# A change to a kernel

A Trainium2 kernel in Tile for eight cores. Each change is traced through the code before it is run; then its result is given, and at the end why.

## The reference

~~~python
import numpy as np
import jax
import jax.numpy as jnp
def _softmax(x, axis=-1):
    return jax.nn.softmax(x, axis=axis)
def _gelu(x):
    return jax.nn.gelu(x, approximate=True)
def _silu(x):
    return jax.nn.silu(x)
def _sigmoid(x):
    return jax.nn.sigmoid(x)
def _layernorm(x, axis=-1, eps=1e-05):
    m = jnp.mean(x, axis=axis, keepdims=True)
    v = jnp.var(x, axis=axis, keepdims=True)
    return (x - m) / jnp.sqrt(v + eps)
def _scatter_add(tgt, idx, src, axis=0):
    return tgt.at[idx].add(src)
def _segment_sum(src, seg, n):
    return jax.ops.segment_sum(src, seg, n)
kernel_name = 'mk_seq_postln_d1_jaxref_r8_450cb3'
def setup_float32(seed: int=0):
    np.random.seed(seed)
    _w = jnp.asarray
    def _L0_attn_setup():
        import jax, jax.numpy as jnp
        import numpy as np
        import math
        EMBED_DIM = 128
        NUM_HEADS = 16
        HEAD_DIM = EMBED_DIM // NUM_HEADS
        key = jax.random.key(0)
        ks = jax.random.split(key, 5)
        B, S, D = (2, 256, EMBED_DIM)
        s = 1.0 / math.sqrt(D)
        x = jax.random.normal(ks[0], (B, S, D), dtype=jnp.float32)
        W_qkv = jax.random.normal(ks[1], (3 * D, D), dtype=jnp.float32) * s
        b_qkv = jax.random.normal(ks[2], (3 * D,), dtype=jnp.float32) * 0.01
        W_out = jax.random.normal(ks[3], (D, D), dtype=jnp.float32) * s
        b_out = jax.random.normal(ks[4], (D,), dtype=jnp.float32) * 0.01
        return {'x': x, 'W_qkv': W_qkv, 'b_qkv': b_qkv, 'W_out': W_out, 'b_out': b_out}
    _L0_attn_in = _L0_attn_setup()
    def _L0_ffn_setup():
        import jax, jax.numpy as jnp
        import numpy as np
        TOP_K = 8
        key = jax.random.key(0)
        ks = jax.random.split(key, 6)
        B, S, D, F, E = (2, 128, 128, 64, 64)
        x = jax.random.normal(ks[0], (B, S, D), dtype=jnp.float32)
        centroids = jax.random.normal(ks[1], (E, D), dtype=jnp.float32) * 0.05
        expert_biases = jnp.zeros((E,), dtype=jnp.float32)
        Ws_up = jax.random.normal(ks[2], (D, F), dtype=jnp.float32) / np.sqrt(D)
        Ws_down = jax.random.normal(ks[3], (F, D), dtype=jnp.float32) / np.sqrt(F)
        W_up = jax.random.normal(ks[4], (E, D, F), dtype=jnp.float32) / np.sqrt(D)
        W_down = jax.random.normal(ks[5], (E, F, D), dtype=jnp.float32) / np.sqrt(F)
        return {'x': x, 'centroids': centroids, 'expert_biases': expert_biases, 'Ws_up': Ws_up, 'Ws_down': Ws_down, 'W_up': W_up, 'W_down': W_down}
    _L0_ffn_in = _L0_ffn_setup()
    _d = {'L0_attn_x': _L0_attn_in['x'], 'L0_attn_W_qkv': _L0_attn_in['W_qkv'], 'L0_attn_b_qkv': _L0_attn_in['b_qkv'], 'L0_attn_W_out': _L0_attn_in['W_out'], 'L0_attn_b_out': _L0_attn_in['b_out'], 'L0_ffn_centroids': _L0_ffn_in['centroids'], 'L0_ffn_expert_biases': _L0_ffn_in['expert_biases'], 'L0_ffn_Ws_up': _L0_ffn_in['Ws_up'], 'L0_ffn_Ws_down': _L0_ffn_in['Ws_down'], 'L0_ffn_W_up': _L0_ffn_in['W_up'], 'L0_ffn_W_down': _L0_ffn_in['W_down']}
    _x0 = _d['L0_attn_x']
    _d['L0_attn_x'] = jax.random.normal(jax.random.fold_in(jax.random.key(0), 1), (4, 1024, 128), dtype=_x0.dtype)
    del _x0
    return _d
def reference_float32(L0_attn_x, L0_attn_W_qkv, L0_attn_b_qkv, L0_attn_W_out, L0_attn_b_out, L0_ffn_centroids, L0_ffn_expert_biases, L0_ffn_Ws_up, L0_ffn_Ws_down, L0_ffn_W_up, L0_ffn_W_down):
    def _L0_attn_ref(x, W_qkv, b_qkv, W_out, b_out):
        import jax, jax.numpy as jnp
        import numpy as np
        import math
        EMBED_DIM = 128
        NUM_HEADS = 16
        HEAD_DIM = EMBED_DIM // NUM_HEADS
        B, S, D = x.shape
        H, Hd = (NUM_HEADS, HEAD_DIM)
        slopes = jnp.power(2.0, 8.0 * jnp.arange(0, -H, -1, dtype=jnp.float32) / H)
        qkv = x @ W_qkv.T + b_qkv
        qkv = qkv.reshape(B, S, 3, H, Hd).transpose(2, 0, 3, 1, 4)
        q, k, v = (qkv[0], qkv[1], qkv[2])
        scores = jnp.einsum('bhqd,bhkd->bhqk', q, k) / math.sqrt(Hd)
        pos = jnp.arange(S)
        rel = jnp.abs(pos[None, :] - pos[:, None]).astype(jnp.float32)
        bias = -slopes[:, None, None] * rel
        probs = jax.nn.softmax(scores + bias[None], axis=-1)
        out = jnp.einsum('bhqk,bhkd->bhqd', probs, v)
        out = out.transpose(0, 2, 1, 3).reshape(B, S, D)
        return out @ W_out.T + b_out
    def _L0_ffn_ref(x, centroids, expert_biases, Ws_up, Ws_down, W_up, W_down):
        import jax, jax.numpy as jnp
        import numpy as np
        TOP_K = 8
        B, S, D = x.shape
        E = centroids.shape[0]
        T = B * S
        xf = x.reshape(T, D)
        shared = jax.nn.silu(xf @ Ws_up) @ Ws_down
        aff = xf @ centroids.T
        biased = aff + expert_biases
        _, idx = jax.lax.top_k(biased, TOP_K)
        sel = jnp.take_along_axis(aff, idx, axis=1)
        w = jax.nn.sigmoid(sel)
        w = w / (jnp.sum(w, axis=-1, keepdims=True) + 1e-08)
        cw = jnp.zeros((T, E), dtype=x.dtype).at[jnp.arange(T)[:, None], idx].add(w)
        h = jax.nn.silu(jnp.einsum('td,edf->etf', xf, W_up))
        y = jnp.einsum('etf,efd->etd', h, W_down)
        routed = jnp.einsum('etd,te->td', y, cw)
        return (shared + routed).reshape(B, S, D)
    x = L0_attn_x
    x = _layernorm(x + _L0_attn_ref(x, L0_attn_W_qkv, L0_attn_b_qkv, L0_attn_W_out, L0_attn_b_out), axis=-1)
    x = _layernorm(x + _L0_ffn_ref(x, L0_ffn_centroids, L0_ffn_expert_biases, L0_ffn_Ws_up, L0_ffn_Ws_down, L0_ffn_W_up, L0_ffn_W_down), axis=-1)
    return x
_drawn_inputs = setup_float32
def setup_float32(seed=0):
    import zlib
    import numpy as np
    out = dict(_drawn_inputs(seed))
    spreads = {'L0_ffn_expert_biases': (0.0, 0.1)}
    factors = {}
    for name, (base, spread) in spreads.items():
        noise = np.random.default_rng([zlib.crc32(name.encode()), seed]).standard_normal(out[name].shape)
        drawn = base * np.exp(spread * noise) if base else spread * noise
        out[name] = jnp.asarray(drawn.astype(out[name].dtype))
    for name, factor in factors.items():
        out[name] = (out[name] * factor).astype(out[name].dtype)
    return out
def setup_inputs():
    return {k: jnp.asarray(v).astype(jnp.bfloat16) for k, v in setup_float32(0).items()}
def reference(**inputs):
    out = reference_float32(**{k: v.astype(jnp.float32) for k, v in inputs.items()})
    return jax.tree.map(lambda v: v.astype(jnp.bfloat16), out)
~~~

## The kernel

This version passes the check below. Parts that the changes do not touch are left out, as marked.

~~~python
from collections import deque
from itertools import chain
import numpy as np
import ml_dtypes
import concourse.bass as bass
import concourse.tile as tile
from concourse import mybir
from concourse.masks import make_identity
BF = mybir.dt.bfloat16
F32 = mybir.dt.float32
ACTF = mybir.ActivationFunctionType
ALU = mybir.AluOpType
AX = mybir.AxisListType
ET = mybir.EngineType
S = 1024
H = 16
E = 64
NQ = 512
GROUPS = [(0, 256), (256, 128), (384, 128)]
NA = 384
MOE_ORDER = {ET.PE, ET.Activation, ET.DVE}
KD = 9
KF = 32
RT8 = float(np.sqrt(8.0))
SHIFT = 40.0
SMAX = 96.0
RDEN_HI = float(np.exp(8.0 + SHIFT))
DEN_HI = float(np.exp(80.0))
DIST = [(SMAX + 8.0 + 24.0) * 2.0 ** (0.5 * h) for h in range(H)]
NB = 6
TORD = (3, 2, 1, 0)
def input_shard_spec():
    return {"L0_attn_x": (("core_a", "core_b"), None, None)}
def _bf(a):
    return np.asarray(a, dtype=np.float32).astype(ml_dtypes.bfloat16)
# ... lines 36 to 85 left out
    units, cur, used = [], [], 0
# ... lines 87 to 99 left out
def kernel(tc, ins, outs):
# ... lines 101 to 110 left out
    slope_d = nc.inline_tensor(
        np.concatenate([np.tile(slopes[None, :], (128, 1)), ((rows >= 0) & (rows < KD)).astype(np.float32)], axis=1), name="slope_tab"
# ... lines 113 to 116 left out
    cw_d = [nc.dram_tensor(f"cw_scratch{g}", [2, 32, n], BF) for g, (_, n) in enumerate(GROUPS[:-1])]
# ... lines 118 to 123 left out
    ):
        def st(shape, dt, name):
            return cst.tile(shape, dt, name=name)
# ... lines 127 to 129 left out
        idb = st([128, 128], BF, "idb")
# ... lines 131 to 139 left out
        ebias = st([128, E], BF, "ebias")
        wsu = st([128, 64], BF, "wsu")
        wsd = st([64, 128], BF, "wsd")
        wu = st([128, E, 64], BF, "wu")
        wd = st([128, 32, 128], BF, "wd")
# ... lines 145 to 181 left out
        attT2 = st([128, 1, 128], BF, "attT2")
# ... lines 183 to 194 left out
        pf = st([128, 128], F32, "pf")
        cvec = st([128, 3, 4], F32, "cvec")
        xT = st([128, S], BF, "xT")
        qT = st([128, 2, 4, NQ], BF, "qT")
        kT = st([128, 4, S], BF, "kT")
        wvo = st([128, 2, 128], BF, "wvo")
        x1 = st([128, 4, 128], F32, "x1")
        x1T = st([128, NQ], F32, "x1T")
        x1b = st([128, NQ], BF, "x1b")
        cwT = st([64, NQ], BF, "cwT")
        res = st([128, 4, 128], BF, "res")
        sel = st([64, E, 64], BF, "sel")
        cenT = st([128, 64], F32, "cenT")
        biasb = st([128, 128], F32, "biasb")
        cwb = [st([128, 32, n], BF, f"cwb{g}") for g, (_, n) in enumerate(GROUPS[:-1])]
        at = [st([128, n // 128, H, 8], BF, f"at{g}") for g, (_, n) in enumerate(GROUPS)]
        osb_all = st([128, 4, NQ], F32, "osb")
        osb = [osb_all[:, :, c0:c0 + n] for c0, n in GROUPS]
        def s_tile(name):
            return psS.tile([128, 2, 512], F32, name=name, tag="S")
        sus = []
        for g, (c0, n) in enumerate(GROUPS):
# ... lines 217 to 224 left out
        for i, (g, t, us, _, _) in enumerate(sus):
            for hh in range(2):
                if us[hh] is not None:
                    lastu[(g, t, hh)] = i
        def scores(i):
            g, t, us, _, _ = sus[i]
            tiles = []
            work = [[], []]
            for hh in range(2):
                if us[hh] is None:
                    tiles.append(None)
                    continue
                sp = s_tile("sp")
                tiles.append(sp)
                for kb, a, b, kind, off in us[hh][0]:
                    for e in range(2):
                        work[hh].append((sp[:, e, off:off + b - a], 32 * (2 * hh + e), kb, a, b, kind))
            for j in range(0, max(len(w) for w in work), 2):
                for hh in range(2):
                    for o, r0, kb, a, b, kind in work[hh][j:j + 2]:
                        kk = KD if kind == "d" else KF
                        nc.tensor.matmul(
                            o, lhsT=kT[r0:r0 + kk, t, kb * 128:(kb + 1) * 128],
                            rhs=qT[r0:r0 + kk, 1 if kind == "m" else 0, t, a:b],
                            start=True, stop=True,
                        )
            return tiles
        def exps(i, tiles):
            g, t, us, _, _ = sus[i]
            ps = []
            for hh in range(2):
                if us[hh] is None:
                    ps.append(None)
                    continue
                unit, used = us[hh]
                p = wk.tile([128, 2, 512], BF, name="p", tag="p", bufs=8)
                nc.scalar.activation(p[:, :, 0:used], tiles[hh][:, :, 0:used], ACTF.Exp, scale=float(1.0 / RT8))
                ps.append(p)
            return ps
        def masks(i, ps):
            g, t, us, _, _ = sus[i]
            for hh in range(2):
                if us[hh] is None:
                    continue
                hp = 4 * t + 2 * hh
                p = ps[hh]
                for kb, a, b, kind, off in us[hh][0]:
                    if kind == "d":
                        m0 = a - 128 * kb
                        nc.vector.tensor_mul(
                            p[:, :, off:off + b - a], p[:, :, off:off + b - a], mask[:, hp:hp + 2, m0:m0 + b - a]
                        )
        def exact_attention():
            dist = wk.tile([128, 1920], F32, name="dist", tag="dist", bufs=1)
            nc.sync.dma_start(out=dist[:], in_=dist_d[:, :])
            slope = wk.tile([128, H + 4], F32, name="slope", tag="slope", bufs=1)
            nc.sync.dma_start(out=slope[:], in_=slope_d[:, :])
            osx = wk.tile([32, H, 128], F32, name="osx", tag="osx", bufs=1)
            with tc.For_i(0, 4) as jj:
                with tc.For_i(0, 4) as t, tc.For_i(0, 4) as gi:
                    qm = wk.tile([128, 128], BF, name="xqm", tag="xqm", bufs=1)
# ... lines 286 to 289 left out
                    vt = wk.tile([128, 8, 32], BF, name="xvt", tag="xvt", bufs=1)
# ... lines 291 to 297 left out
                    sb = wk.tile([128, 2, 512], F32, name="xsb", tag="xsb", bufs=1)
# ... lines 299 to 302 left out
                    mx = wk.tile([128, 1], F32, name="xmx", tag="xmx")
                    nc.vector.tensor_reduce(mx[:], sb[:].rearrange("p a n -> p (a n)"), axis=AX.X, op=ALU.max)
                    nc.vector.tensor_scalar(mx[:], mx[:], -1.0 / RT8, None, op0=ALU.mult)
                    p = wk.tile([128, 2, 512], BF, name="p", tag="p", bufs=8)
                    nc.scalar.activation(p[:], sb[:], ACTF.Exp, bias=mx[:], scale=1.0 / RT8)
                    tp = psS.tile([128, 8, 128], BF, name="xtp", tag="S")
# ... lines 309 to 311 left out
                    p2 = wk.tile([128, 8, 128], BF, name="p", tag="p", bufs=8)
                    nc.vector.tensor_copy(p2[:], tp[:])
                    o = psO.tile([32, 128], F32, name="xo", tag="O")
# ... lines 315 to 319 left out
                for e in range(4):
                    nc.vector.tensor_copy(
                        osb_all[32 * e:32 * e + 32, :, bass.ds(jj * 128, 128)],
                        osx[:].rearrange("p (t g) q -> p t g q", g=4)[:, :, e, :],
                    )
            norm_t(0, 2, 4)
            for g in range(len(GROUPS) - 1):
                for _ in fill_post(g):
                    pass
            norm_t(2, 1, 4)
            for _ in pre_post(2):
                pass
        def norm_out(dn, j0, nt):
            stats = wk.tile([128, nt, 6], F32, name="stats2", tag="stats2")
            mv = wk.tile([128, nt, 2], F32, name="mv2", tag="mv2")
            for j in range(nt):
                nc.vector.bn_stats(stats[:, j, :], dn[:, j, :])
                nc.vector.bn_aggr(mv[:, j, :], stats[:, j, :])
            rstd = rstd_of(mv, nt)
            yield
            for j in range(nt):
                nc.vector.tensor_scalar(
                    res[:, j0 + j, :], dn[:, j, :], mv[:, j, 0:1], rstd[:, j:j + 1], op0=ALU.subtract, op1=ALU.mult
                )
        lastg = len(GROUPS) - 1
        mu = [(g, u) for g, (_, n) in enumerate(GROUPS) for u in range(n // 32)]
        dn_a = [None]
        dn_b = {}
        def shared(g0, c0, n, shs=None):
            sh = s_tile("sh")[0:64, 0, 0:n]
            nc.tensor.matmul(sh, lhsT=wsu[:], rhs=x1b[:, c0:c0 + n], start=True, stop=True)
            if shs is None:
                shs = wk.tile([64, n], BF, name=f"shs{g0}", tag=f"shs{g0}", bufs=1)
            nc.scalar.activation(shs[:], sh, ACTF.Silu)
            return shs
        def up(k, hs=None):
# ... lines 356 to 365 left out
            if hs is None:
                hs = wk.tile([128, npu, n], BF, name="hs", tag="hs", bufs=5)
# ... lines 368 to 383 left out
        def gate(k, hs, gs=None, bv=None):
            g, u = mu[k]
            c0, n = GROUPS[g]
            npu = 1024 // n
            if gs is None:
                gs = wk.tile([128, npu, n], BF, name="gs", tag="gs", bufs=4)
            if g < len(cwb):
                nc.vector.tensor_mul(gs[:], hs[:], cwb[g][:, u * npu:(u + 1) * npu, :])
            else:
                nc.vector.tensor_mul(gs[:], hs[:], bv)
            return gs
        def down(k, gs):
# ... lines 396 to 398 left out
            for i in range(npu):
                pr = u * npu + i
                if c0 < NA:
                    nc.tensor.matmul(
                        dn_a[0][:, c0:c0 + n], lhsT=wd[:, pr, :], rhs=gs[:, i, :], start=False, stop=(pr == 31),
                        skip_group_check=True,
                    )
                else:
                    nc.tensor.matmul(
                        dn_b[0][:, 0, :], lhsT=gs[:, i, :], rhs=wd[:, pr, :], start=False, stop=(pr == 31),
                        skip_group_check=True,
                    )
        oacc = {}
        def pvs(i, ps):
            g, t, us, fst, lst = sus[i]
            c0, n = GROUPS[g]
            if fst:
                oacc["turn"] ^= 1
# ... lines 417 to 446 left out
        with tc.manual_schedule(engines={ET.PE, ET.Activation, ET.DVE}):
            nc.scalar.activation(warm[:], warm[:], ACTF.Exp)
            wu0 = s_tile("wu0")
            def warm_up(k):
                for _ in range(k):
                    nc.tensor.matmul(wu0[:, 0, :], lhsT=zero[:, 0:128], rhs=zero[:], start=True, stop=True)
            warm_up(6)
            wT = psM.tile([128, 3, 128], BF, name="wT", tag="M")
# ... lines 455 to 463 left out
            for half in range(2):
# ... lines 465 to 474 left out
                if half == 0:
# ... lines 476 to 485 left out
                    k0 = psM.tile([128, 512], F32, name="k0", tag="M")
                    q0 = psO.tile([128, 512], F32, name="q0", tag="O")
# ... lines 488 to 495 left out
            def evac_k(t, ps, c0, a, b):
                nc.vector.scalar_tensor_tensor(
                    kT[:, t, c0 + a:c0 + b], ps[:, a:b], cvec[:, 0, t:t + 1], tabs[:, c0 + a:c0 + b], op0=ALU.add, op1=ALU.add
                )
            def proj_k(t, c0, ps):
                nc.tensor.matmul(ps, lhsT=wpad[:, 1, t, :], rhs=xT[:, c0:c0 + 512], start=True, stop=True)
                evac_k(t, ps, c0, 0, 512)
            def evac_q(t, ps, w, a, b):
                nc.vector.scalar_tensor_tensor(
                    qT[:, w, t, a:b], ps[:, a:b], cvec[:, 1 + w, t:t + 1], tabs[:, S + a:S + b],
                    op0=ALU.add, op1=ALU.add if w == 0 else ALU.subtract,
                )
            def evac_v(half, ps):
                nc.vector.tensor_copy(
                    vaug[:, half * 4:half * 4 + 4, :, 0:8], ps.rearrange("p (b h m) -> p b h m", b=4, m=8)
                )
            def proj_v(half, ps, late=False):
                for j in range(4):
                    kb = half * 4 + j
                    nc.tensor.matmul(
                        ps[:, j * 128:(j + 1) * 128], lhsT=xT[:, kb * 128:(kb + 1) * 128], rhs=wvo[:, 0, :], start=True, stop=True
                    )
                if not late:
                    evac_v(half, ps)
# ... lines 520 to 524 left out
            m1 = psM.tile([128, 512], F32, name="m1", tag="M")
# ... lines 526 to 529 left out
            def fill_setup():
                def k_step(t, c0):
                    ps = psM.tile([128, 512], F32, name="f", tag="M")
                    nc.tensor.matmul(ps[:], lhsT=wpad[:, 1, t, :], rhs=xT[:, c0:c0 + 512], start=True, stop=True)
                    yield
                    evac_k(t, ps[:], c0, 0, 512)
                    yield
                def q_step(t):
                    ps = psM.tile([128, 512], F32, name="f", tag="M")
                    nc.tensor.matmul(ps[:], lhsT=wpad[:, 0, t, :], rhs=xT[:, 0:512], start=True, stop=True)
                    yield
                    for w in range(2):
                        evac_q(t, ps[:], w, 0, 512)
                    yield
                def v_step():
                    ps = psM.tile([128, 512], F32, name="f", tag="M")
                    proj_v(1, ps[:], True)
                    yield
                    evac_v(1, ps[:])
                    yield
# ... lines 550 to 562 left out
                ps = psM.tile([128, 256], BF, name="f", tag="M")
# ... lines 564 to 568 left out
                bvr = wk.tile([128, 128], BF, name="bvr", tag="bvr")
                nc.vector.tensor_copy(bvr[:], bvc[:].broadcast_to([128, 128]))
                yield
                ps = psM.tile([128, 128], F32, name="f", tag="M")
# ... lines 573 to 577 left out
            def guard():
                onesb = tabs[:, S + NQ:].rearrange("p (t h) -> p t h", t=2)
                top = wk.tile([NB, 4], F32, name="gtop", tag="gtop")
                for i, sq in enumerate((sqq, sqk[:, :, 0:512], sqk[:, :, 512:1024])):
                    ps = psM.tile([NB, 512], F32, name="f", tag="M")
# ... lines 583 to 592 left out
                ps = psM.tile([1, 1], F32, name="f", tag="M")
# ... lines 594 to 597 left out
            def check():
                ps = s_tile("f")[0:1, 0, 0:128]
                nc.tensor.matmul(ps, lhsT=onef[:], rhs=dens[:].rearrange("p w j h o -> p (w j h o)"), start=True, stop=True)
                yield
                junk = wk.tile([1, 128], F32, name="junk", tag="junk", bufs=1)
                nc.vector.scalar_tensor_tensor(
                    junk[:], ps, 1.0, lim[:], op0=ALU.mult, op1=ALU.is_le, accum_out=flagi[:]
                )
            def norm_g(g, ta, tb, check_it=False):
                nt = GROUPS[g][1] // 128
                m = tb - ta
                ot = psM.tile([128, nt, m, 128], F32, name="ot", tag="M")
                for t in range(ta, tb):
                    for j in range(nt):
                        nc.tensor.transpose(ot[:, j, t - ta, :], osb[g][:, t, j * 128:(j + 1) * 128], idf[:])
                yield
                ov = ot[:].rearrange("p j t (g m) -> p j (t g) m", m=32)
                j0 = GROUPS[g][0] // 128
                rden = dens[:, 1, j0:j0 + nt, 4 * ta:4 * tb, :]
                nc.vector.reciprocal(rden, ov[:, :, :, 8:9])
                nc.vector.tensor_copy(dens[:, 0, j0:j0 + nt, 4 * ta:4 * tb, :], ov[:, :, :, 8:9])
                chk = check() if check_it else iter(())
                next(chk, None)
                nc.vector.tensor_mul(
                    at[g][:, :, 4 * ta:4 * tb, :], ov[:, :, :, 0:8], rden.broadcast_to([128, nt, 4 * m, 8])
                )
                next(chk, None)
            def norm_t(*a):
                for _ in norm_g(*a):
                    pass
            def norm_step(g, t):
                yield from norm_g(g, t, 4)
                yield
            def pre_post(g):
                nt = GROUPS[g][1] // 128
                yield from norm_g(g, 0, {0: 2, 1: 4, 2: 1}[g], g == 2)
                yield
                aT = psM.tile([128, nt, 128], BF, name="aT", tag="M")
                for j in range(nt):
                    nc.tensor.transpose(aT[:, j, :], at[g][:, j].rearrange("p h m -> p (h m)"), idb[:])
                yield
                attT = attT2 if g == 2 else wk.tile([128, nt, 128], BF, name="attT", tag="attT")
                nc.vector.tensor_copy(attT[:], aT[:])
                return attT
            def fill_post(g):
                c0, n = GROUPS[g]
                nt = n // 128
                j0 = c0 // 128
                if g == 2:
                    attT = attT2
                else:
                    attT = yield from pre_post(g)
                    yield
                z = psM.tile([128, nt, 128], F32, name="z", tag="M")
                for j in range(nt):
                    jj = j0 + j
                    nc.tensor.matmul(z[:, j, :], lhsT=xT[:, 128 * jj:128 * jj + 128], rhs=idb[:], start=True, stop=False)
                    nc.tensor.matmul(z[:, j, :], lhsT=attT[:, j, :], rhs=wvo[:, 1, :], start=False, stop=True)
                yield
                zsb = wk.tile([128, nt, 128], F32, name="zsb", tag="zsb")
                nc.vector.tensor_add(zsb[:], z[:], biasb[:].unsqueeze(1).broadcast_to([128, nt, 128]))
                stats = wk.tile([128, nt, 6], F32, name="stats", tag="stats")
                mv = wk.tile([128, nt, 2], F32, name="mv", tag="mv")
# ... lines 661 to 674 left out
                xt = psM.tile([128, nt, 128], F32, name="xt", tag="M")
# ... lines 676 to 681 left out
                af = psM.tile([128, nt, E], F32, name="af", tag="M")
# ... lines 683 to 687 left out
                sg = wk.tile([128, nt, E], F32, name="sg", tag="sg")
                nc.scalar.activation(sg[:], af[:], ACTF.Tanh, scale=0.5)
                bi = wk.tile([128, nt, E], F32, name="bi", tag="bi")
                nc.vector.tensor_add(bi[:], af[:], ebias[:].unsqueeze(1).broadcast_to([128, nt, E]))
                top = wk.tile([128, nt, 8], F32, name="top", tag="top")
                rep = wk.tile([128, nt, E], F32, name="rep", tag="rep")
# ... lines 694 to 698 left out
                msk = wk.tile([128, nt, E], F32, name="msk", tag="msk")
# ... lines 700 to 702 left out
                w2 = wk.tile([128, nt, E], F32, name="w2", tag="w2")
                nc.vector.tensor_scalar(sg[:], sg[:], 0.5, 0.5, op0=ALU.mult, op1=ALU.add)
                nc.vector.tensor_mul(w2[:], sg[:], msk[:])
                sm = wk.tile([128, nt, 1], F32, name="sm", tag="sm")
# ... lines 707 to 709 left out
                cw = wk.tile([128, nt, E], BF, name="cw", tag="cw")
# ... lines 711 to 715 left out
                cT = psM.tile([64, nt, 128], BF, name="cT", tag="M")
                for j in range(nt):
                    nc.tensor.transpose(cT[:, j, :], cw[:, j, :], idb[:])
                yield
                nc.vector.tensor_copy(cwT[:, c0:c0 + n], cT[:].rearrange("p j q -> p (j q)"))
                if g == 0:
                    spread(g)
                yield
            def spread(g):
                    c0, n = GROUPS[g]
                    nc.sync.dma_start(out=cw_d[g][:, :, :].rearrange("two i n -> i two n"), in_=cwT[:, c0:c0 + n])
                    for e2 in range(2):
                        nc.sync.dma_start(
                            out=cwb[g][64 * e2:64 * e2 + 64].rearrange("p i n -> p (i n)"),
                            in_=cw_d[g][e2].rearrange("i n -> (i n)").unsqueeze(0).partition_broadcast(64),
                        )
            def rstd_of(mv, nt):
                vpe = wk.tile([128, nt], F32, name="vpe", tag="vpe")
                nc.vector.tensor_scalar(vpe[:], mv[:, :, 1], 1e-5, None, op0=ALU.add)
                rstd = wk.tile([128, nt], F32, name="rstd", tag="rstd")
                nc.gpsimd.tensor_tensor(rstd[:], vpe[:], nhalf[:, 0:nt], op=ALU.pow)
                return rstd
            fills = deque([fill_setup(), guard()])
            def fill_step():
                while fills:
                    try:
                        next(fills[0])
                        return True
                    except StopIteration:
                        fills.popleft()
                return False
            def add_fill(gen):
                fills.append(gen)
            pend = deque()
            def retire():
                i, ps = pend.popleft()
                pvs(i, ps)
                g, t, _, _, lst = sus[i]
                if lst and (g, t) == (0, 2):
                    return norm_step(g, t)
                if lst and t == TORD[-1] and g < 2:
                    return fill_post(g)
                return iter(())
            oacc["bank"] = psO.tile([128, 2, 256], F32, name="o", tag="O")
            oacc["turn"] = 0
            oacc[0] = oacc["bank"][:, 1, :]
            def keep_busy(cols):
                while cols > 0:
                    n = oacc[0].shape[1]
                    nc.tensor.matmul(
                        oacc[0], lhsT=zero[:, 0:128], rhs=xT[:, 0:n], start="live" not in oacc, stop=True, skip_group_check=True
                    )
                    cols -= n
            for i in range(len(sus)):
                used = [u[1] for u in sus[i][2] if u is not None]
                span = sum(0.05 + u / 600.0 for u in used)
                light = i >= 13
                ps = exps(i, tiles)
                if len(pend) == 2:
                    add_fill(retire())
                if i == 0:
                    tiles = scores(1)
                keep_busy(1050.0 * span - sum(used) + (512 if light else 0) - (512 if 1 < i < 13 else 0))
                fill_step()
                fill_step()
                if 0 < i < len(sus) - 1:
                    tiles = scores(i + 1)
                if light:
                    fill_step()
                    fill_step()
                masks(i, ps)
                pend.append((i, ps))
            retire()
            add_fill(norm_step(2, 1))
            fill_step()
            keep_busy(512)
            fill_step()
            retire()
            fill_step()
            keep_busy(256)
            fill_step()
            ahead = [up(0)]
# ... lines 798 to 806 left out
        with tc.If(safe < 128, preferred_fallthrough_block=False):
            exact_attention()
            for k in range(2):
                up(k, ahead[k])
                gate(k, ahead[k], gated[k])
            shared("a", 0, NA, shs)
        with tc.manual_schedule(engines=MOE_ORDER):
            spread(1)
            def fill_out(g):
                c0, n = GROUPS[g]
                ds = wk.tile([128, n], F32, name="dsa", tag="dsa", bufs=2)
                nc.vector.tensor_add(ds[:], dn_a[0][:, c0:c0 + n], x1T[:, c0:c0 + n])
                yield
                dt = s_tile("dta")[:, 0, 0:n].rearrange("p (j d) -> p j d", d=128)
                for j in range(n // 128):
                    nc.tensor.transpose(dt[:, j, :], ds[:, j * 128:(j + 1) * 128], idf[:])
                yield from norm_out(dt, c0 // 128, n // 128)
                send(g)
                yield
            def open_b(shs):
                dn = psM.tile([128, 1, 128], F32, name="dnb", tag="M")
                nc.tensor.matmul(dn[:, 0, :], lhsT=pf[:], rhs=x1[:, NA // 128, :], start=True, stop=False, skip_group_check=True)
                nc.tensor.matmul(dn[:, 0, :], lhsT=shs[:], rhs=wsd[:], start=False, stop=False, skip_group_check=True)
                dn_b[0] = dn
            def post_b():
                c0, n = GROUPS[2]
                j = c0 // 128
                z = psM.tile([128, 1, 128], F32, name="z", tag="M")
                nc.tensor.matmul(z[:, 0, :], lhsT=xT[:, 128 * j:128 * j + 128], rhs=idb[:], start=True, stop=False)
                nc.tensor.matmul(z[:, 0, :], lhsT=attT2[:, 0, :], rhs=wvo[:, 1, :], start=False, stop=True)
                zsb = wk.tile([128, 128], F32, name="zsb", tag="zsb")
                nc.vector.tensor_add(zsb[:], z[:, 0, :], biasb[:])
                stats = wk.tile([128, 6], F32, name="stats", tag="stats")
                mv = wk.tile([128, 1, 2], F32, name="mv", tag="mv")
                nc.vector.bn_stats(stats[:], zsb[:])
                nc.vector.bn_aggr(mv[:, 0, :], stats[:])
                rstd = rstd_of(mv, 1)
                yield
                nc.vector.tensor_scalar(
                    x1[:, j, :], zsb[:], mv[:, 0, 0:1], rstd[:, 0:1], op0=ALU.subtract, op1=ALU.mult
                )
                yield
                xt = psM.tile([128, 128], F32, name="xt", tag="M")
                nc.tensor.transpose(xt[:], x1[:, j, :], pf[:])
                yield
                nc.vector.tensor_copy(x1T[:, c0:c0 + n], xt[:])
                nc.scalar.copy(x1b[:, c0:c0 + n], xt[:])
                yield
                af = psM.tile([128, E], F32, name="af", tag="M")
                nc.tensor.matmul(af[:], lhsT=x1T[:, c0:c0 + n], rhs=cenT[:], start=True, stop=True)
                yield
                bi = wk.tile([128, E], F32, name="bi", tag="bi")
                nc.vector.tensor_add(bi[:], af[:], ebias[:])
                sg = wk.tile([128, E], F32, name="sg", tag="sg")
                nc.scalar.activation(sg[:], af[:], ACTF.Tanh, scale=0.5)
                top = wk.tile([128, 8], F32, name="top", tag="top")
                rep = wk.tile([128, E], F32, name="rep", tag="rep")
                nc.vector.max(top[:], bi[:])
                nc.vector.match_replace(out=rep[:], in_to_replace=top[:], in_values=bi[:], imm_value=-3.0e38)
                msk = wk.tile([128, E], F32, name="msk", tag="msk")
                nc.vector.tensor_tensor(msk[:], rep[:], bi[:], op=ALU.not_equal)
                yield
                nc.vector.tensor_scalar(sg[:], sg[:], 0.5, 0.5, op0=ALU.mult, op1=ALU.add)
                w2 = wk.tile([128, E], F32, name="w2", tag="w2")
                sm = wk.tile([128, 1], F32, name="sm", tag="sm")
                nc.vector.scalar_tensor_tensor(
                    w2[:], sg[:], 1.0, msk[:], op0=ALU.mult, op1=ALU.mult, accum_out=sm[:]
                )
                nc.vector.tensor_scalar(sm[:], sm[:], 1e-8, None, op0=ALU.add)
                nc.vector.reciprocal(sm[:], sm[:])
                cw = wk.tile([128, E], BF, name="cw", tag="cw")
                nc.vector.tensor_scalar(cw[:], w2[:], sm[:, 0:1], None, op0=ALU.mult)
                yield
                cT = psM.tile([64, 128], BF, name="cT", tag="M")
                nc.tensor.transpose(cT[:], cw[:], idb[:])
                yield
                nc.vector.tensor_copy(cwT[:, c0:c0 + n], cT[:])
                yield
            def moe():
                hs = deque()
                gs = dict(enumerate(gated))
                outs_ = deque()
                nu = len(mu)
                left = [n // 32 for _, n in GROUPS]
                post = post_b()
                def fill_out_b():
                    yield from norm_out(dn_b[0], NA // 128, 1)
                    send(lastg)
                    yield
                def u():
                    k = nu - left_up[0]
                    if k < nu:
                        hs.append(up(k))
                        left_up[0] -= 1
                def g(bv=None):
                    k = len(gs)
                    gs[k] = gate(k, hs.popleft(), bv=bv)
                def d(k):
                    down(k, gs[k])
                    gr = mu[k][0]
                    left[gr] -= 1
                    if left[gr] == 0:
                        outs_.append(fill_out_b() if gr == lastg else fill_out(gr))
                def p():
                    next(post, None)
                def o():
                    for it in list(outs_):
                        if next(it, 0) == 0:
                            outs_.remove(it)
                left_up = [nu - 2]
                p()
                u()
                u()
                dn_a[0] = psO.tile([128, NA], F32, name="dna", tag="O")
# ... lines 921 to 955 left out
            o4 = out.rearrange("(b) (hf j p) d -> p b hf j d", hf=2, p=128)
            def send(k):
                ev, (c0, n) = every[k], GROUPS[k]
                cc.remote_dma_broadcast_einops(
                    ev[:], res[:].rearrange("p j d -> p (j d)")[:, c0:c0 + n],
                    remote_sem=cc.sems[k], repeat="R p f -> S p R f",
                )
            def store(cc, k):
                ev, (c0, n) = every[k], GROUPS[k]
                cc.wait_inc(cc.sems[k], 16, acquire=[ev[:]])
                for j in range(n // 128):
                    jj = c0 // 128 + j
                    for hf in range(2):
                        dj = jj if hf == 0 else 3 - jj
                        src = ev[:, :, j * 128:(j + 1) * 128].rearrange("p (b hf) d -> p b hf d", hf=2)
                        (nc.sync if hf == 0 else nc.scalar).dma_start(out=o4[:, :, hf, dj, :], in_=src[:, :, hf, :])
# ... lines 972 to 977 left out
~~~

## The check

Each version is built for the chip and then run in the instruction-level simulator with its race detector on. The run must end, and the outputs must be finite and agree with the reference within bounds. A version can fail by a data race, a semaphore race, a deadlock, NaN or inf, wrong values, a read of memory that it has not written, or a refusal by the build. The simulator fills memory that was never written with NaN and refuses most reads of bytes that still belong to an earlier tile. Tile gives a tile its slot at its first write; tiles of one tag take their slots in the order in which the code first writes them, while other ready work may be reordered; a deadlock over slots is found when the kernel is built.

## Change 1, to the kernel above

~~~diff
--- before.py
+++ after.py
@@ -17,7 +17,7 @@
 E = 64
 NQ = 512
 GROUPS = [(0, 256), (256, 128), (384, 128)]
-NA = 384
+NA = 256
 MOE_ORDER = {ET.PE, ET.Activation, ET.DVE}
 KD = 9
 KF = 32
@@ -179,7 +179,7 @@
         nc.gpsimd.memset(nhalf[:], -0.5)
         onev = st([128, 1], BF, "onev")
         nc.gpsimd.memset(onev[:], 1.0)
-        attT2 = st([128, 1, 128], BF, "attT2")
+        attT2 = st([128, 2, 128], BF, "attT2")
         okn = st([NB, 1], BF, "okn")
         dens = st([128, 2, 4, H, 1], F32, "dens")
         lim = st([1, 128], F32, "lim")
@@ -323,9 +323,9 @@
                         osx[:].rearrange("p (t g) q -> p t g q", g=4)[:, :, e, :],
                     )
             norm_t(0, 2, 4)
-            for g in range(len(GROUPS) - 1):
-                for _ in fill_post(g):
-                    pass
+            for _ in fill_post(0):
+                pass
+            norm_t(1, 0, 4)
             norm_t(2, 1, 4)
             for _ in pre_post(2):
                 pass
@@ -342,7 +342,7 @@
                     res[:, j0 + j, :], dn[:, j, :], mv[:, j, 0:1], rstd[:, j:j + 1], op0=ALU.subtract, op1=ALU.mult
                 )
         lastg = len(GROUPS) - 1
-        mu = [(g, u) for g, (_, n) in enumerate(GROUPS) for u in range(n // 32)]
+        mu = [(g, u) for g in (0, 2, 1) for u in range(GROUPS[g][1] // 32)]
         dn_a = [None]
         dn_b = {}
         def shared(g0, c0, n, shs=None):
@@ -405,7 +405,7 @@
                     )
                 else:
                     nc.tensor.matmul(
-                        dn_b[0][:, 0, :], lhsT=gs[:, i, :], rhs=wd[:, pr, :], start=False, stop=(pr == 31),
+                        dn_b[0][:, g - 1, :], lhsT=gs[:, i, :], rhs=wd[:, pr, :], start=False, stop=(pr == 31),
                         skip_group_check=True,
                     )
         oacc = {}
@@ -629,25 +629,22 @@
                 yield from norm_g(g, t, 4)
                 yield
             def pre_post(g):
-                nt = GROUPS[g][1] // 128
-                yield from norm_g(g, 0, {0: 2, 1: 4, 2: 1}[g], g == 2)
-                yield
-                aT = psM.tile([128, nt, 128], BF, name="aT", tag="M")
-                for j in range(nt):
-                    nc.tensor.transpose(aT[:, j, :], at[g][:, j].rearrange("p h m -> p (h m)"), idb[:])
-                yield
-                attT = attT2 if g == 2 else wk.tile([128, nt, 128], BF, name="attT", tag="attT")
+                yield from norm_g(g, 0, 2 if g == 0 else 1, g == 2)
+                yield
+                aT = psM.tile([128, 2, 128], BF, name="aT", tag="M")
+                for j in range(2):
+                    src = at[0][:, j] if g == 0 else at[1 + j][:, 0]
+                    nc.tensor.transpose(aT[:, j, :], src.rearrange("p h m -> p (h m)"), idb[:])
+                yield
+                attT = attT2 if g == 2 else wk.tile([128, 2, 128], BF, name="attT", tag="attT")
                 nc.vector.tensor_copy(attT[:], aT[:])
                 return attT
             def fill_post(g):
                 c0, n = GROUPS[g]
                 nt = n // 128
                 j0 = c0 // 128
-                if g == 2:
-                    attT = attT2
-                else:
-                    attT = yield from pre_post(g)
-                    yield
+                attT = yield from pre_post(g)
+                yield
                 z = psM.tile([128, nt, 128], F32, name="z", tag="M")
                 for j in range(nt):
                     jj = j0 + j
@@ -718,8 +715,7 @@
                     nc.tensor.transpose(cT[:, j, :], cw[:, j, :], idb[:])
                 yield
                 nc.vector.tensor_copy(cwT[:, c0:c0 + n], cT[:].rearrange("p j q -> p (j q)"))
-                if g == 0:
-                    spread(g)
+                spread(g)
                 yield
             def spread(g):
                     c0, n = GROUPS[g]
@@ -753,8 +749,10 @@
                 g, t, _, _, lst = sus[i]
                 if lst and (g, t) == (0, 2):
                     return norm_step(g, t)
-                if lst and t == TORD[-1] and g < 2:
+                if lst and (g, t) == (0, TORD[-1]):
                     return fill_post(g)
+                if lst and (g, t) in ((1, TORD[-1]), (2, 1)):
+                    return norm_step(g, t)
                 return iter(())
             oacc["bank"] = psO.tile([128, 2, 256], F32, name="o", tag="O")
             oacc["turn"] = 0
@@ -773,20 +771,14 @@
                 ps = exps(i, tiles)
                 if len(pend) == 2:
                     add_fill(retire())
-                if i == 0:
-                    tiles = scores(1)
-                keep_busy(1050.0 * span - sum(used) + (512 if light else 0) - (512 if 1 < i < 13 else 0))
                 fill_step()
+                if i + 1 < len(sus):
+                    tiles = scores(i + 1)
                 fill_step()
-                if 0 < i < len(sus) - 1:
-                    tiles = scores(i + 1)
-                if light:
-                    fill_step()
-                    fill_step()
+                keep_busy(1100.0 * span - sum(used) - 200 + (512 if i < 3 else 0))
                 masks(i, ps)
                 pend.append((i, ps))
             retire()
-            add_fill(norm_step(2, 1))
             fill_step()
             keep_busy(512)
             fill_step()
@@ -811,7 +803,6 @@
                 gate(k, ahead[k], gated[k])
             shared("a", 0, NA, shs)
         with tc.manual_schedule(engines=MOE_ORDER):
-            spread(1)
             def fill_out(g):
                 c0, n = GROUPS[g]
                 ds = wk.tile([128, n], F32, name="dsa", tag="dsa", bufs=2)
@@ -824,63 +815,81 @@
                 send(g)
                 yield
             def open_b(shs):
-                dn = psM.tile([128, 1, 128], F32, name="dnb", tag="M")
-                nc.tensor.matmul(dn[:, 0, :], lhsT=pf[:], rhs=x1[:, NA // 128, :], start=True, stop=False, skip_group_check=True)
-                nc.tensor.matmul(dn[:, 0, :], lhsT=shs[:], rhs=wsd[:], start=False, stop=False, skip_group_check=True)
+                dn = psM.tile([128, 2, 128], F32, name="dnb", tag="M")
+                for j in range(2):
+                    nc.tensor.matmul(
+                        dn[:, j, :], lhsT=pf[:], rhs=x1[:, NA // 128 + j, :], start=j == 0, stop=False, skip_group_check=True
+                    )
+                    nc.tensor.matmul(
+                        dn[:, j, :], lhsT=shs[:, 128 * j:128 * j + 128], rhs=wsd[:], start=False, stop=False, skip_group_check=True
+                    )
                 dn_b[0] = dn
             def post_b():
-                c0, n = GROUPS[2]
-                j = c0 // 128
-                z = psM.tile([128, 1, 128], F32, name="z", tag="M")
-                nc.tensor.matmul(z[:, 0, :], lhsT=xT[:, 128 * j:128 * j + 128], rhs=idb[:], start=True, stop=False)
-                nc.tensor.matmul(z[:, 0, :], lhsT=attT2[:, 0, :], rhs=wvo[:, 1, :], start=False, stop=True)
-                zsb = wk.tile([128, 128], F32, name="zsb", tag="zsb")
-                nc.vector.tensor_add(zsb[:], z[:, 0, :], biasb[:])
-                stats = wk.tile([128, 6], F32, name="stats", tag="stats")
-                mv = wk.tile([128, 1, 2], F32, name="mv", tag="mv")
-                nc.vector.bn_stats(stats[:], zsb[:])
-                nc.vector.bn_aggr(mv[:, 0, :], stats[:])
-                rstd = rstd_of(mv, 1)
-                yield
-                nc.vector.tensor_scalar(
-                    x1[:, j, :], zsb[:], mv[:, 0, 0:1], rstd[:, 0:1], op0=ALU.subtract, op1=ALU.mult
-                )
-                yield
-                xt = psM.tile([128, 128], F32, name="xt", tag="M")
-                nc.tensor.transpose(xt[:], x1[:, j, :], pf[:])
-                yield
-                nc.vector.tensor_copy(x1T[:, c0:c0 + n], xt[:])
-                nc.scalar.copy(x1b[:, c0:c0 + n], xt[:])
-                yield
-                af = psM.tile([128, E], F32, name="af", tag="M")
-                nc.tensor.matmul(af[:], lhsT=x1T[:, c0:c0 + n], rhs=cenT[:], start=True, stop=True)
-                yield
-                bi = wk.tile([128, E], F32, name="bi", tag="bi")
-                nc.vector.tensor_add(bi[:], af[:], ebias[:])
-                sg = wk.tile([128, E], F32, name="sg", tag="sg")
+                j0 = NA // 128
+                z = psM.tile([128, 2, 128], F32, name="z", tag="M")
+                for j in range(2):
+                    jj = j0 + j
+                    nc.tensor.matmul(z[:, j, :], lhsT=xT[:, 128 * jj:128 * jj + 128], rhs=idb[:], start=True, stop=False)
+                    nc.tensor.matmul(z[:, j, :], lhsT=attT2[:, j, :], rhs=wvo[:, 1, :], start=False, stop=True)
+                zsb = wk.tile([128, 2, 128], F32, name="zsb", tag="zsb")
+                nc.vector.tensor_add(zsb[:], z[:], biasb[:].unsqueeze(1).broadcast_to([128, 2, 128]))
+                stats = wk.tile([128, 2, 6], F32, name="stats", tag="stats")
+                mv = wk.tile([128, 2, 2], F32, name="mv", tag="mv")
+                for j in range(2):
+                    nc.vector.bn_stats(stats[:, j, :], zsb[:, j, :])
+                for j in range(2):
+                    nc.vector.bn_aggr(mv[:, j, :], stats[:, j, :])
+                rstd = rstd_of(mv, 2)
+                yield
+                for j in range(2):
+                    nc.vector.tensor_scalar(
+                        x1[:, j0 + j, :], zsb[:, j, :], mv[:, j, 0:1], rstd[:, j:j + 1], op0=ALU.subtract, op1=ALU.mult
+                    )
+                yield
+                xt = psM.tile([128, 2, 128], F32, name="xt", tag="M")
+                for j in range(2):
+                    nc.tensor.transpose(xt[:, j, :], x1[:, j0 + j, :], pf[:])
+                yield
+                nc.vector.tensor_copy(x1T[:, NA:NQ], xt[:].rearrange("p j q -> p (j q)"))
+                nc.scalar.copy(x1b[:, NA:NQ], xt[:].rearrange("p j q -> p (j q)"))
+                yield
+                af = psM.tile([128, 2, E], F32, name="af", tag="M")
+                for j in range(2):
+                    nc.tensor.matmul(
+                        af[:, j, :], lhsT=x1T[:, NA + 128 * j:NA + 128 * j + 128], rhs=cenT[:], start=True, stop=True
+                    )
+                yield
+                bi = wk.tile([128, 2, E], F32, name="bi", tag="bi")
+                nc.vector.tensor_add(bi[:], af[:], ebias[:].unsqueeze(1).broadcast_to([128, 2, E]))
+                sg = wk.tile([128, 2, E], F32, name="sg", tag="sg")
                 nc.scalar.activation(sg[:], af[:], ACTF.Tanh, scale=0.5)
-                top = wk.tile([128, 8], F32, name="top", tag="top")
-                rep = wk.tile([128, E], F32, name="rep", tag="rep")
-                nc.vector.max(top[:], bi[:])
-                nc.vector.match_replace(out=rep[:], in_to_replace=top[:], in_values=bi[:], imm_value=-3.0e38)
-                msk = wk.tile([128, E], F32, name="msk", tag="msk")
+                top = wk.tile([128, 2, 8], F32, name="top", tag="top")
+                rep = wk.tile([128, 2, E], F32, name="rep", tag="rep")
+                for j in range(2):
+                    nc.vector.max(top[:, j, :], bi[:, j, :])
+                for j in range(2):
+                    nc.vector.match_replace(
+                        out=rep[:, j, :], in_to_replace=top[:, j, :], in_values=bi[:, j, :], imm_value=-3.0e38
+                    )
+                msk = wk.tile([128, 2, E], F32, name="msk", tag="msk")
                 nc.vector.tensor_tensor(msk[:], rep[:], bi[:], op=ALU.not_equal)
                 yield
                 nc.vector.tensor_scalar(sg[:], sg[:], 0.5, 0.5, op0=ALU.mult, op1=ALU.add)
-                w2 = wk.tile([128, E], F32, name="w2", tag="w2")
-                sm = wk.tile([128, 1], F32, name="sm", tag="sm")
-                nc.vector.scalar_tensor_tensor(
-                    w2[:], sg[:], 1.0, msk[:], op0=ALU.mult, op1=ALU.mult, accum_out=sm[:]
-                )
+                w2 = wk.tile([128, 2, E], F32, name="w2", tag="w2")
+                sm = wk.tile([128, 2, 1], F32, name="sm", tag="sm")
+                nc.vector.tensor_mul(w2[:], sg[:], msk[:])
+                nc.vector.tensor_reduce(sm[:], w2[:], axis=AX.X, op=ALU.add)
                 nc.vector.tensor_scalar(sm[:], sm[:], 1e-8, None, op0=ALU.add)
                 nc.vector.reciprocal(sm[:], sm[:])
-                cw = wk.tile([128, E], BF, name="cw", tag="cw")
-                nc.vector.tensor_scalar(cw[:], w2[:], sm[:, 0:1], None, op0=ALU.mult)
-                yield
-                cT = psM.tile([64, 128], BF, name="cT", tag="M")
-                nc.tensor.transpose(cT[:], cw[:], idb[:])
-                yield
-                nc.vector.tensor_copy(cwT[:, c0:c0 + n], cT[:])
+                cw = wk.tile([128, 2, E], BF, name="cw", tag="cw")
+                nc.vector.tensor_mul(cw[:], w2[:], sm[:].broadcast_to([128, 2, E]))
+                yield
+                cT = psM.tile([64, 2, 128], BF, name="cT", tag="M")
+                for j in range(2):
+                    nc.tensor.transpose(cT[:, j, :], cw[:, j, :], idb[:])
+                yield
+                nc.vector.tensor_copy(cwT[:, NA:NQ], cT[:].rearrange("p j q -> p (j q)"))
+                spread(1)
                 yield
             def moe():
                 hs = deque()
@@ -889,9 +898,9 @@
                 nu = len(mu)
                 left = [n // 32 for _, n in GROUPS]
                 post = post_b()
-                def fill_out_b():
-                    yield from norm_out(dn_b[0], NA // 128, 1)
-                    send(lastg)
+                def fill_out_b(g):
+                    yield from norm_out(dn_b[0][:, g - 1:g], GROUPS[g][0] // 128, 1)
+                    send(g)
                     yield
                 def u():
                     k = nu - left_up[0]
@@ -906,7 +915,7 @@
                     gr = mu[k][0]
                     left[gr] -= 1
                     if left[gr] == 0:
-                        outs_.append(fill_out_b() if gr == lastg else fill_out(gr))
+                        outs_.append(fill_out(gr) if gr == 0 else fill_out_b(gr))
                 def p():
                     next(post, None)
                 def o():
~~~

### Trace

1. Hunks in order.
   - `NA` goes 384→256.
   - `attT2` grows to [128,2,128], 256 bytes more per partition.
   - `exact_attention` runs `fill_post(0)`, `norm_t(1,0,4)`, `norm_t(2,1,4)`, `pre_post(2)`.
   - `mu` takes groups in the order 0, 2, 1.
   - `down` writes `dn_b[0][:, g - 1, :]`.
   - `pre_post` always transposes two blocks, taken from `at[0]` or from `at[1]` and `at[2]`.
   - `fill_post` loses its g==2 arm and always calls `spread(g)`.
   - `retire` returns norm steps for (1,0) and (2,1).
   - The attention loop has two fill steps per trip, with `scores` between them, and the explicit `norm_step(2, 1)` is gone.
   - The early `spread(1)` is gone.
   - `open_b` and `post_b` handle two blocks, and `post_b` ends with `spread(1)`.
   - `fill_out_b(g)` serves groups 1 and 2.

2. Column split. With NA=256, group 0 (c0=0) satisfies `c0 < NA`, while groups 1 (256) and 2 (384) do not. So `dn_a` is [128,256] and `dn_b` receives columns g-1 = 0 and 1. `shared("a", 0, NA, shs)` reads x1b[:,0:256], which `fill_post(0)` fills. `mu` becomes k=0..7 group 0, k=8..11 group 2, k=12..15 group 1, so nu stays 16. The head of `down` that binds `g` is left out.

3. Do the two accumulation groups of `dnb` spoil each other? The tile is 2·128·4 = 1024 bytes, inside one bank. j=0 issues `start=j == 0`, which clears the bits of the whole 2 KiB bank, then adds the shs product into columns 0–127. j=1 issues start=False onto columns 128–255, whose bits are clear, so it overwrites; the next matmul there adds. Every `down` matmul has start=False. This is the idiom the Trainium skill's "PSUM — Partial Sum Buffer" gives: `first_mm` only on the first matmul issued in the bank, with disjoint columns. Matmuls start and complete in order, so the clear precedes the rest.

4. Is the bank read while PE still writes it? Group 2 finishes at k=11, and `fill_out_b(2)` runs `bn_stats` on `dn_b[0][:, 1:2]` while k=12..15 write columns 0–127. Both go through the same tile, and Tile's bank tracker orders any same-bank pair of two engines within a tensor. That costs time only. The slice is [128,1,128], so `dn[:, j, :]` with j=0 is valid. `j0` is 256//128=2 for group 1 and 3 for group 2, giving distinct columns of `res`; `send(g)` uses sems[g].

5. `pre_post(2)` sources. It needs at[1] for all heads and at[2] for all t. `norm_step(1, 0)` covers t 0..3 of group 1: `ot` is [128,1,4,128] F32, exactly 2 KiB. `norm_step(2, 1)` covers t 1..3 of group 2. `norm_g(2, 0, 1, True)` covers t=0 and runs the check afterwards, when every `dens` entry has been written, provided the two steps ran.

6. Is `norm_step(2, 1)` ever lost? The two `retire()` calls after the loop discard their results, so the last unit of (2,1) must be retired inside the loop, as N-3 or earlier. Group 2 has queries 384..511 and t=0 runs last. Its second half holds heads 2 and 3, with DIST[3] = 128·2^1.5 = 362. Reach is keys 22..873: kb0 about 105 columns, kb1–kb5 128 each, kb6 about 106, roughly 851 columns. A unit holds 512, so (2,0) needs two units, and N-2 and N-1 are both t=0. Then (2,1) ends at N-3, and at i=N-1 `if len(pend) == 2: add_fill(retire())` queues the generator. The packing code is left out, so this rests on DIST and the 512-column tile.

7. Is the queue drained? After that add, two fill steps follow in trip N-1 and four more after the loop. `norm_step` needs two steps if it stands first. `fill_post(0)` and `norm_step(1, 0)` were queued many trips earlier. What lines 798–806 drain is not shown.

8. Fill timing against `scores`. Formerly 2(i+1) fill steps preceded `scores(i + 1)`; now it is 2i+1. Does a read of kT or qT precede its evacuation? Steps come in pairs of matmul and evacuation, so i evacuations are done. Group 0, t=3 takes four units (8·256/512), so t=2 is first read by `scores(4)` at i=3, after three evacuations. An order such as k(3,512), q(2), k(2,0) fits exactly, v next is in time for `pvs(2)` at i=4 (eight steps), and later pairs fit too. The real order in fill_setup is left out. It stays a risk, not a fault on the printed lines.

9. `keep_busy` is moved after `scores`. It still follows `retire()` in the same trip, so `oacc` is in the same state; zero weights add zero and negative counts skip the loop. S tiles of trip i+1 are still requested after `exps(i)`.

10. `post_b` operands. Yields: rstd, x1, xt, x1T/x1b, af, msk, cw, cT, end: nine, as before, so the hidden `p()` calls still match in number. z, xt, af and cT are each at most 1 KiB, one bank. The z groups for j=0 and j=1 are opened and closed in turn, so clearing bits loses no sum. `nc.vector.tensor_add(zsb...)` has one PSUM input. `sm` as [128,2,1] broadcasts to [128,2,E], the form `norm_g` uses for `rden`. `zsb`, `stats` and the others share tags already sized for nt=2 by `fill_post(0)`.

11. `spread(1)`. It writes `cw_d[1]` and `cwb[1]` right after the cwT copy of columns 256..511, so its source is written first. The reader is `gate(12..15)`, later than the ninth `p()`. Removing the early call matches, since cwT[:,256:384] is now made only in `post_b`. In the exact path `fill_post(0)` spreads group 0 only.

12. Order 0, 2, 1 in `moe`. `up(8)` now reads x1b[:,384:512], written in the fourth `p()` segment, and `gate(8)` takes the `bv` arm, since 2 < len(cwb) = 2 is false. If the hidden loop passes `bv` at fixed k≥12, `tensor_mul` gets None; if it steps `post` too late, x1b is read unwritten. The loop, spread_pe and the `shared` call feeding `open_b` (which must be 256 wide) are left out. Putting group 2 first does suit them: its weights go out by PE while the DMA of `spread(1)` travels.

13. Weighing. The printed lines hold no fault. The riskiest printed access is the shared `dnb` bank, closed by `start=j == 0` and by Tile's bank dependencies. The remaining doubt lies in the unseen `moe` order and the tighter setup fills, either of which would show as G or H. A pass is forecast.

Verdict before the run: it passes the check (chance of passing: 66 in 100).

### Result

The version passed the check.

## Why change 1 passed

A near version gave wrong values:

~~~text
AssertionError: relative error 6.405688e-01 > 2e-2
assert 0.6405688138993875 < 0.02
~~~

From that version to this one:

~~~diff
--- before.py
+++ after.py
@@ -772,11 +772,9 @@
                 if len(pend) == 2:
                     add_fill(retire())
-                if i == 0:
-                    tiles = scores(1)
-                keep_busy(1050.0 * span - sum(used) - (512 if 1 < i < 13 else 200))
                 fill_step()
+                if i + 1 < len(sus):
+                    tiles = scores(i + 1)
                 fill_step()
-                if 0 < i < len(sus) - 1:
-                    tiles = scores(i + 1)
+                keep_busy(1100.0 * span - sum(used) - 200 + (512 if i < 3 else 0))
                 masks(i, ps)
                 pend.append((i, ps))
@@ -821,5 +819,5 @@
                 for j in range(2):
                     nc.tensor.matmul(
-                        dn[:, j, :], lhsT=pf[:], rhs=x1[:, NA // 128 + j, :], start=True, stop=False, skip_group_check=True
+                        dn[:, j, :], lhsT=pf[:], rhs=x1[:, NA // 128 + j, :], start=j == 0, stop=False, skip_group_check=True
                     )
                     nc.tensor.matmul(
~~~

The easiest place to break is the bank that groups 1 and 2 now share: `dn = psM.tile([128, 2, 128], F32, name="dnb", tag="M")` takes 1024 bytes, inside one 2 KiB bank.

The deciding rule is the Trainium skill's, in "PSUM — Partial Sum Buffer". A `first_mm` matmul clears the written-bits of its whole bank in the quadrants it writes, not the data, and a later matmul without it overwrites where the bit is clear.

`start=j == 0` issues that clear once, before anything is summed. Block 1 finds clear bits and overwrites, then adds; every matmul in `down` has `start=False`, so both blocks accumulate on x1 plus the shared expert.

The near version had `start=True` for both blocks. The j=1 matmul came after block 0 already held x1 and the shared product, and cleared block 0's bits. The first `down` matmul of group 1, at `dn_b[0][:, g - 1, :]` with g=1, then overwrote that sum and the rest added to it.

Group 1's 128 of each core's 512 rows thus lost residual and shared term before the layernorm. That fits the finite relative error 0.64; the message does not name the rows. The kernel before the change also used `start=True`, but its tile held one block. The other hunk moves `scores` and the zero-weight `keep_busy` matmuls and changes the column count given to `keep_busy`: the near version gave `scores(1)` no fill step before it, as the passing kernel before the change did, and every later `scores` one step more than the passing version does.

On a chip. No chip run of this version is shown, and a pass in the simulator leaves that open.

The trace in hindsight. The forecast was right. Step 3 decided it: it found the bank-wide clear and closed it with `start=j == 0`, the line the near version lacks.

Step 8 is false in "Formerly 2(i+1) fill steps preceded `scores(i + 1)`": at i=0 the old code called `scores(1)` before any fill step, so 0 against 1 now, and from i=14 the `light` steps added more.

Steps 6, 8, 11 and 12 rested on left-out packing, fill_setup and moe lines; step 8 guessed an order. For the simulator, the pass settles the doubts over fill timing, the draining of `norm_step(2, 1)`, and the `bv` and x1b order in moe.

To carry over. When a change puts a second accumulation group into a PSUM bank and quadrant where the first is still open, check that only the first matmul issued in that bank and quadrant has `start=True` and that the groups use disjoint columns.
